# A change to a kernel

A Trainium2 kernel in raw Bass for eight cores. Each change is traced through the code before it is run; then its result is given, and at the end why.

## The inputs

From the reference program:

~~~python
kernel_name = 'mk_decoder_preln_d1_seqx_r4_022de9'
~~~

The reference program's inputs, by name, type and shape, before any split over the cores:

~~~text
x: float32 [4, 512, 1024]
ctx_4096: float32 [4, 64, 1024]
mask_SxS2_bk0: bool [512, 64]
L0_attn_ln_w: float32 [1024]
L0_attn_ln_b: float32 [1024]
L0_attn_Wq: float32 [1024, 1024]
L0_attn_Wk: float32 [256, 1024]
L0_attn_Wv: float32 [256, 1024]
L0_attn_Wo: float32 [1024, 1024]
L0_xattn_w_q: float32 [1024, 1024]
L0_xattn_w_k: float32 [256, 1024]
L0_xattn_w_v: float32 [256, 1024]
L0_xattn_w_out: float32 [1024, 1024]
L0_ffn_route_w: float32 [8, 1024]
L0_ffn_A: float32 [8, 16, 1024]
L0_ffn_Bw: float32 [8, 1024, 16]
~~~

## The kernel

This version passes the check below. Parts that the changes do not touch are left out, as marked.

~~~python
from contextlib import ExitStack
import concourse.bass as bass
from concourse import mybir
F32 = mybir.dt.float32
F16 = mybir.dt.float16
BF16 = mybir.dt.bfloat16
I32 = mybir.dt.int32
U8 = mybir.dt.uint8
ACT = mybir.ActivationFunctionType
ALU = mybir.AluOpType
AX = mybir.AxisListType
CORES = 8
P = 128
B, S, D = 4, 512, 1024
HALVES = CORES // B
SQ = S // HALVES
C = 64
H, G, DH = 32, 8, 32
R = H // G
E, LR = 8, 16
NT = S // P
QT = SQ // P
KC = D // P
KV = G * DH
EPS = 1e-5
QB = 127.0
MAGIC = 1.5 * 2.0**23
SHRINK = 1.0 / 64
# ... lines 29 to 35 left out
STEPS = HP * NT
LATE = KC * D // 2
class Chain:
    def __init__(self, eng, sem):
        self.eng, self.sem, self.n = eng, sem, 0
    def link(self, ins):
        self.n += 1
        ins.then_inc(self.sem, 1)
        self.eng.wait_ge(self.sem, self.n)
# ... lines 45 to 49 left out
def rsqrt(eng, ch, out, v, tmp, iters=3):
# ... lines 51 to 60 left out
def half_stats(eng, ch, parts, tile, n):
    ins = eng.bn_stats(parts[:, 6 * n:6 * n + 6], tile[:, n * S:(n + 1) * S])
# ... lines 63 to 67 left out
def norm_factors(dve, ch, norm, t):
    own = slice(t, t + 1)
    v, r = norm["va"][:, own], norm["rs"][:, own]
    tmp = norm["tmp"][:, own]
    ch.link(dve.tensor_scalar(v, norm["mv"][:, t, 1:2], EPS, None, ALU.add))
# ... lines 73 to 77 left out
    ch.link(dve.tensor_scalar(v, norm["mv"][:, t, 0:1], -1.0, None, ALU.mult))
    return dve.tensor_tensor(v, v, r, ALU.mult)
def normalise(act, z, norm, xt, t):
    return act.activation(z[:, t, :], xt[:, t, :], ACT.Identity, scale=norm["rs"][:, t:t + 1], bias=norm["va"][:, t:t + 1])
def ring_wait(eng, sem, use, ring):
    if use >= ring:
        eng.wait_ge(sem, use - ring + 1)
# ... lines 85 to 91 stand in the diff
WQ, WK, WV, WO = range(4)
ROWS_K, ROWS_O = KV // P, D // P
def spacing(dve, ch, steps, pos, mean, total, size):
    ch.link(dve.tensor_scalar(mean, total, 1.0 / size, None, ALU.mult))
    ch.link(dve.tensor_scalar(steps, pos, mean, None, ALU.mult))
    ch.link(dve.tensor_scalar(steps.bitcast(I32), steps.bitcast(I32), EXPONENT, None, ALU.bitwise_and))
    return dve.tensor_scalar(steps, steps, 1.5, None, ALU.mult)
def round_row(eng, row, step):
    return eng.tensor_scalar(row, row, step, step, ALU.add, ALU.subtract)
def weight_scale(dve, ch, wm, wr, n, total, size):
    ch.link(dve.tensor_scalar(wm[:, n:n + 1], total, 1.0 / size, EPS, ALU.mult, ALU.max))
    return dve.reciprocal(wr[:, n:n + 1], wm[:, n:n + 1])
# ... lines 104 to 107 left out
def project(nc, a, keep):
    ctx = ExitStack()
    with ctx:
        def sb(name, shape, dt):
            return ctx.enter_context(nc.sbuf_tensor("p_" + name, shape, dt))
        def sem(name):
            return ctx.enter_context(nc.semaphore("p_" + name))
        xt, wm, wr, cst, headsK, headsQ, Vs, id16 = (keep[n] for n in ("xt", "wm", "wr", "cst", "headsK", "headsQ", "Vs", "id16"))
        id32, wsum_o, pos_o = keep["id32"], keep["wsum_o"], keep["pos_o"]
        nat_o = rows_of_wo(keep)
        raw_k = sb("raw_k", [P, KC, KV], F32)
        raw_v = sb("raw_v", [P, KC, KV], F32)
        raw_q = sb("raw_q", [P, KC, D], F32)
# ... lines 121 to 127 stand in the diff
        ones = keep["ones"]
        magic = sb("magic", [P, 1], F32)
        junk = sb("junk", [P, 2, D], BF16)
        wsum = sb("wsum", [P, 2], F32)
        wpart = sb("wpart", [P, KC // 2], F32)
        wguess = sb("wguess", [P, 1], F32)
# ... lines 134 to 140 stand in the diff
        y = [y_first[:, 0], y_first[:, 1], turn_s[:, 0], turn_s[:, 1]]
        bn = sb("bn", [P, NT, 12], F32)
        mv = sb("mv", [P, NT, 2], F32)
        va = sb("va", [P, NT], F32)
        held = sb("held", [P, 1], F32)
        rs = sb("rs", [P, NT], F32)
        tmp = sb("tmp", [P, NT], F32)
# ... lines 148 to 174 stand in the diff
        rounded_act, rounded_pool = sem("rounded_act"), sem("rounded_pool")
        rounded = [sem(f"rounded{n}") for n in range(3)]
        clipped = [sem(f"clipped{n}") for n in range(3)]
        limited = [sem(f"limited{n}") for n in range(3)]
        limited_act, limited_dve = sem("limited_act"), sem("limited_dve")
        cos_k, turned_k, k_hi, k_lo = sem("cos_k"), sem("turned_k"), sem("k_hi"), sem("k_lo")
        cos_done, turned, turned_last, hi_done = sem("cos_done"), sem("turned"), sem("turned_last"), sem("hi_done")
        v_hi = sem("v_hi")
        nat_o_in = keep["nat_o_in"]
# ... lines 184 to 187 left out
        KP = KC // 2
# ... lines 189 to 205 left out
        def query_parts(i):
            buf, at = turn_half(i)
            own = own_heads(i)
# ... lines 209 to 214 stand in the diff
            sp.dma_start(raw_v[:], a["wvT"].rearrange("p (k n) -> p k n", k=KC)).then_inc(raw_v_in, 16)
            sp.dma_start(raw_k[:], a["wkT"].rearrange("p (k n) -> p k n", k=KC)).then_inc(raw_k_in, 16)
            for k in range(KC):
                sp.dma_start(raw_q[:, k, :], a["wqT"][:, k * D:(k + 1) * D]).then_inc(raw_q_in[k], 16)
            nat = a["wo_nat"].rearrange("(p j) n -> p j n", p=P)
            for j in range(ROWS_O):
                sp.dma_start(nat_o[j], nat[:, j, :]).then_inc(nat_o_in[j], 16)
        @block.tensor
        def _(pe):
            def total(use, chunks):
# ... lines 225 to 240 stand in the diff
                for k in range(KC):
                    mm = pe.transpose(rows[:, k * P:(k + 1) * P], lnc[:, i, k:k + 1].broadcast_to([P, P]), id32[:])
                mm.then_inc(ln_full, 1)
            pe.wait_ge(fixed, 2)
            pe.wait_ge(guessed_k, 1)
            total(GUESS_K, [wguess[:]])
            pe.wait_ge(summed_v, 1)
            total(TOTAL_V, [wsum[:, 0:1]])
            pe.wait_ge(summed_k, 1)
# ... lines 250 to 260 stand in the diff
            pe.wait_ge(summed_q, KC // 2)
            total(TOTAL_Q, [wpart[:, i:i + 1] for i in range(KC // 2)])
            keep_warm(pe, WARM_QUERIES, psX, Wt[:, 0, 0:P], Wt[:, 0, 0:S])
            for u in range(UNITS_Q):
                n, kp = divmod(u, KP)
# ... lines 266 to 269 left out
                else:
                    pe.wait_ge(limited[WQ], LIMITED_ON_POOL.index(u) + 1)
                if u == KP:
                    pe.wait_ge(kv_free, 1)
                for k in (2 * kp, 2 * kp + 1):
                    for t in range(QT):
                        mm = pe.matmul(psQ[2 * n + t], aT[:, k, t * P:(t + 1) * P],
# ... lines 277 to 293 stand in the diff
            def limit_unit(u):
                act.wait_ge(clipped[WQ], u + 1)
                act.activation(unit_out(u), unit_in(u), ACT.Copy, bias=-MAGIC).then_inc(limited_act, 1)
            def values_high(t):
                act.wait_ge(kv_full, t + 1)
                act.activation(Vs[:, t, :, 0:DH], psA[:, t, KV:2 * KV].rearrange("p (g d) -> p g d", g=G), ACT.Copy,
                               scale=sx[:, t:t + 1]).then_inc(v_hi, 1)
            def keys_high():
                act.wait_ge(turned_k, NT)
                src = turn_c[:, 0].rearrange("p (t g d) -> p (t g) d", t=NT, g=G)
                dst = headsK.rearrange("p t g (a d) -> p (t g) a d", a=3)[:, :, 0:2, :]
                act.activation(dst, bc(src, 2, 2), ACT.Copy).then_inc(k_hi, 1)
            def queries_high(i):
# ... lines 307 to 310 left out
                buf, at = turn_half(i)
                src = turn_c[:, buf, at].rearrange("p (h d) -> p h d", d=DH)
                dst = own_heads(i).rearrange("p h (a d) -> p h a d", a=3)[:, :, 0:3:2, :]
                act.activation(dst, bc(src, 2, 2), ACT.Copy).then_inc(hi_done, 1)
            def add_pair(w, total):
                return act.activation(junk[:].rearrange("p a n -> p (a n)"), w.rearrange("p k n -> p (k n)"), ACT.Abs, accum_out=total)
            def sum_wq(i):
                for k in (2 * i, 2 * i + 1):
                    act.wait_ge(raw_q_in[k], 16)
                if i >= 1:
                    act.wait_ge(summed_q, i)
# ... lines 322 to 360 stand in the diff
                    scale_unit(u)
                if u in (1, 2, 4, 6):
                    values_high((1, 2, 4, 6).index(u))
                if u - 1 in LIMITED_ON_ACT:
                    limit_unit(u - 1)
# ... lines 366 to 385 stand in the diff
            def limit(n, w, dst):
                pool.wait_ge(clipped[n], 1)
                pool.tensor_scalar(dst, w, 1.0, -MAGIC, ALU.mult, ALU.add).then_inc(limited[n], 1)
            def scale_unit(u):
                w = unit_in(u)
                pool.tensor_scalar(w, w, wr[:, WQ:WQ + 1], MAGIC, ALU.mult, ALU.add).then_inc(rounded_pool, 1)
            def limit_unit(u):
                pool.wait_ge(clipped[WQ], u + 1)
                pool.tensor_scalar(unit_out(u), unit_in(u), 1.0, -MAGIC, ALU.mult, ALU.add).then_inc(limited[WQ], 1)
            def turn_keys(t):
                pool.wait_ge(cos_k, t + 1)
                own = slice(t * KV, (t + 1) * KV)
                pool.tensor_tensor(turn_c[:, 0, own], turn_c[:, 0, own], turn_s[:, 0, own], ALU.add).then_inc(turned_k, 1)
            def keys_low():
                pool.wait_ge(k_hi, 1)
                k_ = headsK.rearrange("p t g c -> p (t g) c")
                pool.tensor_tensor(k_[:, :, 2 * DH:], turn_c[:, 0].rearrange("p (h d) -> p h d", d=DH), k_[:, :, 0:DH],
                                   ALU.subtract).then_inc(k_lo, 1)
            def turn_queries(i):
                pool.wait_ge(cos_done, i + 1)
                buf, at = turn_half(i)
                pool.tensor_tensor(turn_c[:, buf, at], turn_c[:, buf, at], turn_s[:, buf, at], ALU.add).then_inc(turned, 1)
            def queries_low(i):
# ... lines 409 to 427 stand in the diff
            scale_unit(5)
            limit_unit(1)
            limit_unit(2)
# ... lines 431 to 445 left out
        def _(dve):
            ch = Chain(dve, dve_links)
            dve.memset(magic[:], MAGIC).then_inc(fixed, 1)
            dve.memset(ones[:], 1.0).then_inc(fixed, 1)
            dve.memset(Vs[:, :, :, DH:DH + 1], 1.0)
            dve.wait_ge(ident_in, 16)
            ch.link(dve.tensor_copy(id16[:], id32[:]))
            def stats(t):
                dve.wait_ge(x_in[t], 16)
                tile_stats(dve, ch, mv[:, t, :], bn[:, t, :], xt[:, t, :], held[:, 0:1])
# ... lines 456 to 462 stand in the diff
                ch.link(dve.tensor_scalar(rs[:].bitcast(I32), va[:].bitcast(I32), -0.5, RSQRT_SEED, ALU.mult, ALU.add))
                for _ in range(3):
# ... lines 465 to 477 stand in the diff
                else:
                    ch.link(ins)
            def largest(t):
                add_bias(t)
                ins = dve.tensor_reduce(am[:, t:t + 1], y[t], AX.X, ALU.max, apply_absolute_value=True)
                if t % 2 == 1:
                    ch.link(ins)
            def token_scales(i):
# ... lines 486 to 492 stand in the diff
                dve.reciprocal(wr[:, n:n + 1], wm[:, n:n + 1]).then_inc(scaled[n], 1)
            def clip(n, w):
                return dve.tensor_scalar(w, w, MAGIC + 1, MAGIC - 1, ALU.min, ALU.max).then_inc(clipped[n], 1)
            def clip_unit(u):
# ... lines 497 to 499 left out
                    dve.wait_ge(rounded_act, u - sum(v < u for v in SCALED_ON_POOL) + 1)
                clip(WQ, unit_in(u))
# ... lines 502 to 518 stand in the diff
            stats(1)
            weigh_centred(0)
            weigh_centred(1)
# ... lines 522 to 529 stand in the diff
            dve.wait_ge(total_read, GUESS_K + 1)
            ch.link(dve.tensor_scalar(step_k[:], pos_k[:], guess[:], None, ALU.mult))
# ... lines 532 to 551 stand in the diff
                    turn_keys(u - 3)
            for i in range(HALF_TURNS):
                buf, at = turn_half(i)
# ... lines 555 to 567 stand in the diff
                    lower, whole, upper = query_parts(i)
                    dve.tensor_tensor(lower, whole, upper, ALU.subtract)
# ... lines 570 to 580 left out
PIECE = D
RAW_RING = 3
UP = 64.0
NE = E * LR
# ... lines 585 to 591 stand in the diff
def dve_chunks(h):
    return 2 if h % 2 == 1 and h < HP * KC // (2 * KC - 2) or h in (HP - 4, HP - 3, HP - 1) else 1
def attend(nc, a, keep, parts):
    ctx = ExitStack()
    with ctx:
        def sb(name, shape, dt):
            return ctx.enter_context(nc.sbuf_tensor("a_" + name, shape, dt))
        def pb(name, shape, dt=F32):
            return ctx.enter_context(nc.psum_tensor("a_" + name, shape, dt))
        def sem(name):
            return ctx.enter_context(nc.semaphore("a_" + name))
        xt, Wo, wr, cst, headsK, headsQ, Vs, id16 = (keep[n] for n in ("xt", "Wo", "wr", "cst", "headsK", "headsQ", "Vs", "id16"))
# ... lines 604 to 611 stand in the diff
        cf = sb("cf", [P, KC, 2, C], F32)
        magic = sb("magic", [P, 1], F32)
        att = xt[:, QT:, :]
        st = sb("st", [P, ST_RING, 1 + PAIRS, S], F16)
        pt = sb("pt", [P, 3, NT, S], F32)
        lo = sb("lo", [P, 3, NT, S], F16)
# ... lines 618 to 625 left out
        y = pt[:, 0].rearrange("p c q -> p (c q)").rearrange("p (t n) -> p t n", t=QT)
        qi = lo[:, 0].rearrange("p c q -> p (c q)").rearrange("p (t n) -> p t n", t=QT)
        oT = lo[:, 1].rearrange("p c q -> p (c q)").rearrange("p (t k q) -> p t k q", t=QT, k=KC)
        pt_hi = [pt[:, i].bitcast(BF16).rearrange("p c (q e) -> p c q e", e=2)[:, :, :, 1] for i in range(3)]
        psT = pb("psT", [P, 2 * S], F16)
        psM = [pb(f"psM{i}", [P, S]) for i in range(2)]
        psS = [pb(f"psS{i}", [P, S]) for i in range(2)]
# ... lines 633 to 645 stand in the diff
        s_full, s_free = sem("s_full"), sem("s_free")
        zeroed = sem("zeroed")
# ... lines 648 to 652 left out
        mask_in, ln_scale = sem("mask_in"), sem("ln_scale")
# ... lines 654 to 675 left out
        def _(sp):
            def load(i):
                n, at, cols = pieces[i]
                if i >= RAW_RING:
                    sp.wait_ge(done[i % RAW_RING], i // RAW_RING)
                sp.dma_start(raw[:, i % RAW_RING, 0:cols], a[n][:, at:at + cols]).then_inc(raw_in[i % RAW_RING], 16)
# ... lines 682 to 705 left out
        def _(pe):
# ... lines 707 to 709 left out
            def stack(g, n):
                bank = t_bank("stack", g, n)
# ... lines 712 to 714 left out
                for i in range(2):
                    for t in range(QT):
                        at = (S if n == 0 else 0) + i * SQ + t * P
                        mm = pe.transpose(bank[0:96, at:at + P], headsQ[:, t, R * g + 2 * n + i, :], id16[:])
                mm.then_inc(t_full, 1)
            def rows(w):
                g, pr, t = w // PER_G, w // NT % PAIRS, w % NT
                pe.wait_ge(t_free, t_place["stack", g, pr] + 1)
                bank, ring = bank_of(w)
# ... lines 724 to 726 left out
            def max_rows(g):
                pe.wait_ge(m_free, PER_G * (g + 1))
                bank = t_bank("max", g)
# ... lines 730 to 738 left out
            def scores(step):
# ... lines 740 to 744 left out
                elif step == PER_G - NT:
                    pe.wait_ge(t_free, t_place["max", 0] + 1)
                elif step % PER_G == 0:
                    pe.wait_ge(max_row[g % 2], 16 * PAIRS * ((g + 1) // 2))
                ring_wait(pe, s_free, step, 2)
                pe.matmul(psS[step % 2][:], st[0:97, g % ST_RING, 0, c * P:(c + 1) * P], st[0:97, g % ST_RING, 1 + pr, :],
                          start=True, stop=True).then_inc(s_full, 1)
            def weigh(h, t):
                g = h // PAIRS
                if t == 0:
                    pe.wait_ge(lo_dve, h + 1)
                    pe.wait_ge(lo_pool, h + 1)
                    ring_wait(pe, o_free, h, 2)
                q = slice(t * P, (t + 1) * P)
                bank = O[h % 2]
# ... lines 760 to 765 left out
            def project_context(step):
                if step == CTX_AT:
                    pe.wait_ge(ctx_in, 64)
                    pe.wait_ge(wo_scaled, 1)
                wk, wv = (whole[n][:].rearrange("p (k n) -> p k n", k=KC) for n in ("wk", "wv"))
                share = range(3 * KC * (step - CTX_AT) // CTX_STEPS, 3 * KC * (step - CTX_AT + 1) // CTX_STEPS)
                for i, k in (divmod(n, KC) for n in share):
                    if i < 2:
                        mm = pe.matmul(psC[:, i * C:(i + 1) * C], wk[:, k, i * P:(i + 1) * P], cf[:, k, 0, :], start=(k == 0), stop=(k == KC - 1))
                    else:
                        mm = pe.matmul(psC[:, 2 * C:2 * C + KV], cf[:, k].rearrange("p a c -> p (a c)"), wv[:, k, :],
                                       start=(k == 0), stop=(k == KC - 1))
# ... lines 778 to 784 stand in the diff
            stack(1, 0)
            max_rows(0)
# ... lines 787 to 790 left out
            for step in range(STEPS):
# ... lines 792 to 802 left out
                    stack(g + 3, STACK_AT[i])
                if h >= 2:
# ... lines 805 to 813 stand in the diff
            for h in range(HP - 2, HP):
                for t in range(NT):
                    weigh(h, t)
            keep_warm(pe, WARM_OUT, psS[0], st[0:96, 0, 0, 0:P], st[0:96, 0, 0, :])
            def transpose_out(t):
                pe.wait_ge(o_int, t + 1)
                bank = t_bank("out", t)
                for k in range(KC):
                    mm = pe.transpose(bank[:, k * P:(k + 1) * P], qi[:, t, k * P:(k + 1) * P], id16[:])
                mm.then_inc(t_full, 1)
            transpose_out(0)
            for t in range(QT):
                pe.wait_ge(t_free, t_place["out", t] + 1)
                for n in range(2):
                    use = STEPS + 2 * t + n
                    ring_wait(pe, m_free, use, 2)
# ... lines 830 to 836 left out
        def _(act):
            def lay_stack(g, n):
                act.wait_ge(t_full, t_place["stack", g, n] + 1)
                first, num = ((0, 2), (2, 1))[n]
                act.activation(st[0:96, g % ST_RING, first:first + num, :].rearrange("p a q -> p (a q)"), psT[0:96, 0:num * S],
                               ACT.Copy).then_inc(t_free, 1)
            def lay_max(g):
                act.wait_ge(t_full, t_place["max", g] + 1)
                if g == 0:
                    for pr in range(PAIRS):
                        act.activation(st[96:97, 0, 1 + pr, :], psT[0:1, pr * S:(pr + 1) * S],
                                       ACT.Copy).then_inc(t_free if pr == PAIRS - 1 else max_laid, 1)
                    return
                act.activation(ms[:, g % 2, :], psT[0:PAIRS, 0:S], ACT.Copy).then_inc(t_free, 1)
            def exps(step):
                h, c = divmod(step, NT)
# ... lines 853 to 859 stand in the diff
                act.activation(parts[n][0][:, at:at + cols], raw[:, i % RAW_RING, 0:cols], ACT.Copy, scale=UP).then_inc(split_hi, 1)
            def sum_wo(j):
                act.wait_ge(nat_o_round, j + 1)
                if j >= 2:
                    act.wait_ge(summed_o, j - 1)
                act.activation(junk[:, j % 2, :], nat_o[j], ACT.Abs, accum_out=wsum_o[:, 1 + j:2 + j]).then_inc(summed_o, 1)
            def scale_piece(i):
                w = raw[:, i % RAW_RING, :]
                wait_piece(act, i)
                if i == rounds[0]:
                    act.wait_ge(wo_scaled, 1)
                act.activation(w, w, ACT.Identity, scale=wr[:, WO:WO + 1], bias=magic[:]).then_inc(scaled, 1)
# ... lines 872 to 898 left out
            act.activation(y[:, 1, :], att[:, 1, :], ACT.Identity, scale=osq[:, 1:2], bias=magic[:]).then_inc(o_magic, 1)
            for t in range(QT):
                act.wait_ge(t_full, t_place["out", t] + 1)
                act.activation(oT[:, t], psT[:].rearrange("p (k q) -> p k q", k=KC), ACT.Copy).then_inc(t_free, 1)
            act.wait_ge(ctx_full, 1)
            act.activation(ctx_kv[:], psC[:, 0:2 * C + KV], ACT.Copy)
            act.wait_ge(ln_scale, 1)
            normalise(act, z, norm, xt, 0)
        @block.gpsimd
        def _(pool):
            for i, part in enumerate(kB + vB):
                pool.memset(part[:], 0.0).then_inc(zeroed, 1)
            pool.wait_ge(zeroed, 4)
            pool.memset(vB[0][0:C, :, 0, DH:DH + 1], 1.0).then_inc(zeroed, 1)
# ... lines 913 to 922 stand in the diff
                    pool.wait_ge(s_free, step + 1)
                    ins = pool.tensor_tensor(lo[:, h % 3, c, :], pt[:, h % 3, c, :], pt_hi[h % 3][:, c, :], ALU.subtract)
                    if c == NT - 1:
                        ins.then_inc(lo_pool, 1)
                for i in pieces_at(step - 2):
                    if i in rounds:
                        _, at, cols = pieces[i]
                        pool.wait_ge(clipped, rounds.index(i) + 1)
                        pool.tensor_scalar(Wo[:, at:at + cols], raw[:, i % RAW_RING, :], 1.0, -MAGIC, ALU.mult,
                                           ALU.add).then_inc(done[i % RAW_RING], 1)
        @block.vector
        def _(dve):
            ch = Chain(dve, dve_links)
            dve.memset(magic[:], MAGIC).then_inc(fixed, 1)
# ... lines 937 to 941 left out
            def low(h, c):
                dve.wait_ge(s_free, NT * h + c + 1)
                ins = dve.tensor_tensor(lo[:, h % 3, c, :], pt[:, h % 3, c, :], pt_hi[h % 3][:, c, :], ALU.subtract)
                if c == dve_chunks(h) - 1:
                    ins.then_inc(lo_dve, 1)
            def divide(h):
# ... lines 948 to 950 left out
                dve.tensor_tensor(dst, O[h % 2][:, :, 0:DH].rearrange("p (i t) d -> p i t d", i=2),
                                  bc(rc[:, h % 2, :].rearrange("p (i t) -> p i t", i=2), 3, DH), ALU.mult).then_inc(o_free, 1)
            def split_low(i):
                n, at, cols = pieces[i]
                dve.wait_ge(split_hi, splits.index(i) + 1)
                dve.scalar_tensor_tensor(parts[n][1][:, at:at + cols], raw[:, i % RAW_RING, 0:cols], UP, parts[n][0][:, at:at + cols],
                                         ALU.mult, ALU.subtract).then_inc(done[i % RAW_RING], 1)
            def clip_piece(i):
# ... lines 959 to 966 stand in the diff
                maxima(w)
            dve.wait_ge(mask_in, 16)
            dve.tensor_scalar(mb[:], mk[:], -MASKED, MASKED, ALU.mult, ALU.add)
            for step in range(STEPS):
# ... lines 971 to 973 left out
                    maxima(w)
                if h >= 1 and c < dve_chunks(h - 1):
# ... lines 976 to 984 stand in the diff
                    dve.tensor_reduce(oam2[:], att[:, :, 0:2 * DH * EARLY_PAIRS], AX.X, ALU.max, apply_absolute_value=True)
                for i in pieces_at(step - 1):
# ... lines 987 to 999 left out
            dve.tensor_scalar(osq[:], osq[:], cst[:, 2:3], None, ALU.mult).then_inc(o_scale, 1)
            dve.wait_ge(o_scale, 1)
            ch.link(dve.tensor_scalar(y[:, 0, :], att[:, 0, :], osq[:, 0:1], MAGIC, ALU.mult, ALU.add))
            for t in range(QT):
                if t == 1:
                    dve.wait_ge(o_magic, 1)
                dve.tensor_scalar(qi[:, t, :], y[:, t, :], MAGIC, QB, ALU.subtract, ALU.min).then_inc(o_int, 1)
            ch.link(dve.tensor_scalar(osx[:], oam[:], cst[:, 3:4], None, ALU.mult))
            def add_residual(t, n):
                use = STEPS + 2 * t + n
                half = xt[:, t, n * S:(n + 1) * S]
                dve.wait_ge(m_full, use + 1)
                dve.scalar_tensor_tensor(half, psM[use % 2][:], osx[:, t:t + 1], half, ALU.mult, ALU.add).then_inc(m_free, 1)
# ... lines 1013 to 1018 left out
            va, rs = norm["va"][:], norm["rs"][:]
            ch.link(dve.tensor_scalar(va, norm["mv"][:, :, 1], EPS, None, ALU.add))
            rsqrt(dve, ch, rs, va, norm["tmp"][:])
            ch.link(dve.tensor_scalar(va, norm["mv"][:, :, 0], -1.0, None, ALU.mult))
# ... lines 1023 to 1027 left out
NH = 2 * R
# ... lines 1029 to 1032 left out
def finish(nc, a, keep, parts, out):
    ctx = ExitStack()
    with ctx:
        def sb(name, shape, dt):
            return ctx.enter_context(nc.sbuf_tensor("b_" + name, shape, dt))
        def pb(name, shape, dt=F32):
            return ctx.enter_context(nc.psum_tensor("b_" + name, shape, dt))
        def sem(name):
            return ctx.enter_context(nc.semaphore("b_" + name))
# ... lines 1042 to 1054 left out
        for r in range(R):
            own = slice(r * DH, (r + 1) * DH)
# ... lines 1057 to 1059 left out
        for i in range(2):
            own = slice(i * C, (i + 1) * C)
# ... lines 1062 to 1064 left out
        xt = keep["xt"]
# ... lines 1066 to 1084 left out
        psX = [pb(f"psX{i}", [P, S]) for i in range(2)]
        psQ = [pb(f"psQ{i}", [P, S]) for i in range(2)]
        psW = [pb(f"psW{i}", [P, S]) for i in range(2)]
        psC = pb("psC", [P, NH, C])
        psV = pb("psV", [P, S])
        O = psV[:, 0:4 * 2 * (DH + 1)].rearrange("p (a h c) -> p a h c", a=4, h=2)
# ... lines 1091 to 1095 left out
        ln_scale, z_ready = sem("ln_scale"), sem("z_ready")
# ... lines 1097 to 1338 left out
        def _(dve):
# ... lines 1340 to 1351 left out
                tile_stats(dve, ch, norm["mv"][:, t, :], norm["bn"][:, t, :], xt[:, t, :], held[:])
# ... lines 1353 to 1385 left out
            def route(t):
                dve.wait_ge(q_full, q_exp(t) + 1)
                bank = psQ[q_exp(t) % 2]
# ... lines 1389 to 1398 left out
            for i, (src, hi, lower) in enumerate(context_parts):
                dve.wait_ge(ctx_hi, i + 1)
                ins = dve.tensor_tensor(lower, src, hi, ALU.subtract)
# ... lines 1402 to 1439 left out
def build(nc, a, out):
    ctx = ExitStack()
    with ctx:
        def sb(name, shape, dt):
            return ctx.enter_context(nc.sbuf_tensor(name, shape, dt))
# ... lines 1445 to 1447 left out
        keep = {
            "xt": sb("xt", [P, NT, D], F32),
            "Wo": sb("Wo", [P, KC * D], F16),
            "wm": sb("wm", [P, 4], F32),
            "wr": sb("wr", [P, 4], F32),
            "cst": sb("cst", [P, 4], F32),
            "id16": sb("id16", [P, P], F16),
            "id32": sb("id32", [P, P], F32),
            "ones": sb("ones", [P, P], F32),
# ... lines 1457 to 1462 stand in the diff
            "headsQ": heads[:, ends[0]:ends[1]].rearrange("p (t h c) -> p t h c", t=QT, h=H),
            "Vs": heads[:, ends[1]:ends[2]].rearrange("p (t g c) -> p t g c", t=NT, g=G),
        }
        project(nc, a, keep)
        keep["z"] = sb("z", [P, QT, D], F32)
        keep["norm"] = {n: sb(n, [P, QT] + shape, F32) for n, shape in (("bn", [12]), ("mv", [2]), ("va", []), ("rs", []), ("tmp", []))}
# ... lines 1469 to 1476 left out
def kernel(x, ctx_4096, mask_SxS2_bk0, L0_attn_ln_w, L0_attn_ln_b, L0_attn_Wq, L0_attn_Wk, L0_attn_Wv, L0_attn_Wo,
# ... lines 1478 to 1512 left out
    for core in range(CORES):
        b, half = divmod(core, HALVES)
        own = slice(half * SQ, (half + 1) * SQ)
# ... lines 1516 to 1525 left out
~~~

## The check

Each version is built for the chip and then run in the instruction-level simulator with its race detector on. The run must end, and the outputs must be finite and agree with the reference within bounds. A version can fail by a data race, a semaphore race, a deadlock, NaN or inf, wrong values, a read of memory that it has not written, or a refusal by the build. The simulator fills memory that was never written with NaN and refuses most reads of bytes that still belong to an earlier tile.

## Change 1, to the kernel above

~~~diff
--- before.py
+++ after.py
@@ -85,7 +85,7 @@
 def keep_warm(pe, num, bank, lhs, rhs):
     for _ in range(num):
         pe.matmul(bank[:], lhs, rhs, start=True, stop=True)
-WARM_QUERIES, WARM_OUT, WARM_NORM = 8, 10, 24
+WARM_KEYS, WARM_QUERIES, WARM_OUT, WARM_NORM = 10, 8, 10, 24
 WARM_PROJECT = 24
 WARM_TURN = (5, 7)
 WARM_EXPERT = (19, 2, 2)
@@ -121,7 +121,6 @@
         nat_k = sb("nat_k", [P, ROWS_K, D], F32)
         Wt = sb("Wt", [P, KC, 2 * KV + D], F16)
         lnc = sb("lnc", [P, 2, KC], F32)
-        lnw = sb("lnw", [P, D], F32)
         cs = sb("cs", [P, NT, DH], F32)
         sn = sb("sn", [P, NT, DH], F32)
         pos_k = sb("pos_k", [P, ROWS_K], F32)
@@ -134,7 +133,7 @@
         guess = sb("guess", [P, 1], F32)
         step_k = sb("step_k", [P, ROWS_K], F32)
         y_first = sb("y", [P, 2, D], F32)
-        qi = sb("qi", [P, 2, D], F16)
+        step_o = keep["step_o"]
         aT = sb("aT", [P, KC, S], F16)
         turn_c = sb("turn_c", [P, 2, D], F32)
         turn_s = sb("turn_s", [P, 2, D], F32)
@@ -148,27 +147,27 @@
         am = sb("am", [P, NT], F32)
         sq = sb("sq", [P, NT], F32)
         sx = sb("sx", [P, NT], F32)
+        sx_k = sb("sx_k", [P, NT], F32)
+        sx_q = sb("sx_q", [P, QT], F32)
         psA = ctx.enter_context(nc.psum_tensor("p_psA", [P, 4, S], F32))
         psT = [ctx.enter_context(nc.psum_tensor(f"p_psT{i}", [P, S], F32)) for i in range(2)]
         psX = ctx.enter_context(nc.psum_tensor("p_psX", [P, S], F32))
-        psW = ctx.enter_context(nc.psum_tensor("p_psW", [P, 4], F32))
-        turned_act = [bank[:].bitcast(F16) for bank in psT]
+        psW = ctx.enter_context(nc.psum_tensor("p_psW", [P, 5], F32))
         lnw_rows = psA[:, 0:2].rearrange("p a n -> p (a n)")
         lnb_rows = psA[:, 2:4].rearrange("p a n -> p (a n)")
         psQ = [psT[0][:], psT[1][:], psX[:], psA[:, 0]]
-        GUESS_K, TOTAL_V, TOTAL_K, TOTAL_Q = range(4)
+        GUESS_K, TOTAL_V, TOTAL_K, TOTAL_Q, GUESS_O = range(5)
         x_in = [sem(f"x_in{t}") for t in range(NT)]
         ident_in, ln_in, angles_in, pos_k_in, pos_o_in = sem("ident_in"), sem("ln_in"), sem("angles_in"), sem("pos_k_in"), sem("pos_o_in")
         nat_k_in, raw_k_in, raw_v_in = sem("nat_k_in"), sem("raw_k_in"), sem("raw_v_in")
         raw_q_in = [sem(f"raw_q_in{k}") for k in range(KC)]
         fixed = sem("fixed")
-        ln_full, lnw_laid, ln_scale = sem("ln_full"), sem("lnw_laid"), sem("ln_scale")
-        xhat, xw, ln_read = sem("xhat"), sem("xw"), sem("ln_read")
-        tok_scale, q_magic, q_int = sem("tok_scale"), sem("q_magic"), sem("q_int")
+        ln_full, ln_read = sem("ln_full"), sem("ln_read")
+        tok_scale, q_magic = sem("tok_scale"), sem("q_magic")
         t_full, t_free = sem("t_full"), sem("t_free")
         kv_full, kv_free = sem("kv_full"), sem("kv_free")
         q_full = sem("q_full")
-        guessed_k, nat_k_round = sem("guessed_k"), sem("nat_k_round")
+        guessed_k, guessed_o, nat_k_round = sem("guessed_k"), sem("guessed_o"), sem("nat_k_round")
         summed_k, summed_v, summed_q = sem("summed_k"), sem("summed_v"), sem("summed_q")
         totalled, total_read = sem("totalled"), sem("total_read")
         scaled = [sem(f"scaled{n}") for n in range(3)]
@@ -209,6 +208,9 @@
             return own[:, :, DH:2 * DH], turn_c[:, buf, at].rearrange("p (h d) -> p h d", d=DH), own[:, :, 0:DH]
         @block.sync
         def _(sp):
+            sp.dma_start(id32[:], a["ident"]).then_inc(ident_in, 16)
+            sp.dma_start(lnc[:, 0, :], a["ln_w"]).then_inc(ln_in, 16)
+            sp.dma_start(lnc[:, 1, :], a["ln_b"]).then_inc(ln_in, 16)
             for t in range(NT):
                 sp.dma_start(xt[:, t, :], a["x"][t * P:(t + 1) * P, :]).then_inc(x_in[t], 16)
             sp.dma_start(nat_k[:], a["wk_nat"].rearrange("(p j) n -> p j n", p=P)).then_inc(nat_k_in, 16)
@@ -225,16 +227,18 @@
                 if use == TOTAL_V:
                     pe.wait_ge(total_read, 1)
                 elif use >= TOTAL_K:
-                    pe.wait_ge(scaled[(WV, WK)[use - TOTAL_K]], 1)
+                    pe.wait_ge(scaled[(WV, WK, WQ)[use - TOTAL_K]], 1)
                 for i, src in enumerate(chunks):
                     mm = pe.matmul(psW[:, use:use + 1], ones[:], src, start=(i == 0), stop=(i == len(chunks) - 1))
                 mm.then_inc(totalled, 1)
             def transpose_act(t):
-                pe.wait_ge(q_int, t + 1)
-                ring_wait(pe, t_free, t, 2)
-                for k in range(KC):
-                    mm = pe.transpose(turned_act[t % 2][:, k * P:(k + 1) * P], qi[:, t % 2, k * P:(k + 1) * P], id16[:])
-                mm.then_inc(t_full, 1)
+                pe.wait_ge(q_magic, t + 1)
+                for n in range(2):
+                    ring_wait(pe, t_free, 2 * t + n, 2)
+                    for j in range(KP):
+                        k = KP * n + j
+                        mm = pe.transpose(psT[n][:, j * P:(j + 1) * P], y[t][:, k * P:(k + 1) * P], id32[:])
+                    mm.then_inc(t_full, 1)
             pe.wait_ge(ident_in, 16)
             pe.wait_ge(ln_in, 32)
             for i, rows in enumerate((lnw_rows, lnb_rows)):
@@ -250,11 +254,12 @@
             total(TOTAL_K, [wsum[:, 1:2]])
             for t in range(NT):
                 transpose_act(t)
+            keep_warm(pe, WARM_KEYS, psX, ones[:].bitcast(F16)[:, 0:P], Wt[:, 0, 0:S])
             pe.wait_ge(ln_read, 1)
             pe.wait_ge(limited[WK], 1)
             pe.wait_ge(limited[WV], 1)
             for t in range(NT):
-                pe.wait_ge(t_free, t + 1)
+                pe.wait_ge(t_free, 2 * t + 2)
                 for k in range(KC):
                     mm = pe.matmul(psA[:, t], aT[:, k, t * P:(t + 1) * P], Wt[:, k, 0:2 * KV], start=(k == 0), stop=(k == KC - 1))
                 mm.then_inc(kv_full, 1)
@@ -277,17 +282,17 @@
                                        Wt[:, k, 2 * KV + n * S:2 * KV + (n + 1) * S], start=(k == 0), stop=(k == KC - 1))
                         if k == KC - 1:
                             mm.then_inc(q_full, 1)
+            pe.wait_ge(guessed_o, 1)
+            total(GUESS_O, [wsum_o[:, 0:1]])
             pe.wait_ge(cos_done, 1)
             keep_warm(pe, WARM_PROJECT, psT[0], Wt[:, 0, 0:P], Wt[:, 0, 0:S])
         @block.scalar
         def _(act):
-            def to_integers(t):
-                act.wait_ge(tok_scale, t // 2 + 1)
-                act.activation(y[t], y[t], ACT.Identity, scale=sq[:, t:t + 1], bias=magic[:]).then_inc(q_magic, 1)
             def lay_act(t):
-                act.wait_ge(t_full, t + 1)
-                act.activation(aT[:, :, t * P:(t + 1) * P], turned_act[t % 2].rearrange("p (k q) -> p k q", k=KC),
-                               ACT.Copy).then_inc(t_free, 1)
+                for n in range(2):
+                    act.wait_ge(t_full, 2 * t + n + 1)
+                    act.activation(aT[:, KP * n:KP * n + KP, t * P:(t + 1) * P], psT[n][:].rearrange("p (k q) -> p k q", k=KP),
+                                   ACT.Copy, bias=-MAGIC).then_inc(t_free, 1)
             def scale_unit(u):
                 w = unit_in(u)
                 act.activation(w, w, ACT.Identity, scale=wr[:, WQ:WQ + 1], bias=magic[:]).then_inc(rounded_act, 1)
@@ -322,39 +327,27 @@
                 else:
                     act.wait_ge(summed_k, 1)
                 add_pair(raw_q[:, 2 * i:2 * i + 2, :], wpart[:, i:i + 1]).then_inc(summed_q, 1)
-            act.dma_start(id32[:], a["ident"]).then_inc(ident_in, 16)
-            act.dma_start(lnc[:, 0, :], a["ln_w"]).then_inc(ln_in, 16)
-            act.dma_start(lnc[:, 1, :], a["ln_b"]).then_inc(ln_in, 16)
             act.dma_start(pos_k[:], a["pos_k"]).then_inc(pos_k_in, 16)
             act.dma_start(cs[:], a["cos"].rearrange("(t p) d -> p t d", p=P)).then_inc(angles_in, 16)
             act.dma_start(sn[:], a["sin"].rearrange("(t p) d -> p t d", p=P)).then_inc(angles_in, 16)
             act.dma_start(pos_o[:], a["pos_o"]).then_inc(pos_o_in, 16)
             act.wait_ge(fixed, 2)
-            act.wait_ge(ln_full, 1)
-            act.activation(lnw[:], lnw_rows, ACT.Copy).then_inc(lnw_laid, 1)
             act.wait_ge(nat_k_in, 16)
             add_pair(nat_k[:], wguess[:]).then_inc(guessed_k, 1)
-            act.wait_ge(ln_scale, 1)
-            for t in range(2, NT):
-                act.activation(y[t], xt[:, t, :], ACT.Identity, scale=rs[:, t:t + 1], bias=va[:, t:t + 1]).then_inc(xhat, 1)
             act.wait_ge(raw_v_in, 16)
             act.wait_ge(guessed_k, 1)
             add_pair(raw_v[:], wsum[:, 0:1]).then_inc(summed_v, 1)
             act.wait_ge(nat_k_round, ROWS_K)
             act.wait_ge(summed_v, 1)
             add_pair(nat_k[:], wsum[:, 1:2]).then_inc(summed_k, 1)
-            to_integers(0)
-            to_integers(1)
             sum_wq(0)
             lay_act(0)
+            sum_wq(1)
             lay_act(1)
-            to_integers(2)
-            to_integers(3)
-            sum_wq(1)
+            sum_wq(2)
             lay_act(2)
+            sum_wq(3)
             lay_act(3)
-            sum_wq(2)
-            sum_wq(3)
             act.wait_ge(scaled[WQ], 1)
             for u in range(UNITS_Q):
                 if u not in SCALED_ON_POOL:
@@ -366,20 +359,15 @@
             act.wait_ge(pos_o_in, 16)
             act.wait_ge(nat_o_in[0], 16)
             act.wait_ge(summed_q, KC // 2)
-            act.activation(junk[:, 0, :], nat_o[0], ACT.Abs, accum_out=wsum_o[:, 0:1])
+            act.activation(junk[:, 0, :], nat_o[0], ACT.Abs, accum_out=wsum_o[:, 0:1]).then_inc(guessed_o, 1)
             keys_high()
             for i in range(HALF_TURNS):
                 queries_high(i)
         @block.gpsimd
         def _(pool):
-            def scale_ln(t):
-                pool.wait_ge(xhat, t - 1)
-                pool.tensor_tensor(y[t], y[t], lnw[:], ALU.mult).then_inc(xw, 1)
-            def to_halves(t):
-                pool.wait_ge(q_magic, t + 1)
-                if t >= 2:
-                    pool.wait_ge(t_full, t - 1)
-                pool.tensor_scalar(qi[:, t % 2, :], y[t], MAGIC, QB, ALU.subtract, ALU.min).then_inc(q_int, 1)
+            def to_integers(t):
+                pool.wait_ge(tok_scale, t // 2 + 1)
+                pool.tensor_scalar(y[t], y[t], sq[:, t:t + 1], MAGIC, ALU.mult, ALU.add).then_inc(q_magic, 1)
             def divide(n, w):
                 pool.wait_ge(scaled[n], 1)
                 pool.tensor_scalar(w, w, wr[:, n:n + 1], MAGIC, ALU.mult, ALU.add).then_inc(rounded[n], 1)
@@ -409,19 +397,16 @@
                 pool.wait_ge(hi_done, i + 1)
                 lower, whole, upper = query_parts(i)
                 pool.tensor_tensor(lower, whole, upper, ALU.subtract)
-            pool.wait_ge(lnw_laid, 1)
-            for t in range(2, NT):
-                scale_ln(t)
             pool.wait_ge(raw_v_in, 16)
             divide(WV, raw_v[:])
-            to_halves(0)
-            to_halves(1)
             pool.wait_ge(raw_k_in, 16)
             divide(WK, raw_k[:])
+            to_integers(0)
+            to_integers(1)
             limit(WV, raw_v[:], Wt[:, :, KV:2 * KV])
-            to_halves(2)
-            to_halves(3)
             limit(WK, raw_k[:], Wt[:, :, 0:KV])
+            to_integers(2)
+            to_integers(3)
             pool.wait_ge(scaled[WQ], 1)
             scale_unit(3)
             limit_unit(0)
@@ -456,7 +441,6 @@
             def weigh_centred(t):
                 if t == 0:
                     dve.wait_ge(ln_full, 2)
-                    dve.wait_ge(lnw_laid, 1)
                 dve.scalar_tensor_tensor(y[t], xt[:, t, :], mv[:, t, 0:1], lnw_rows, ALU.subtract, ALU.mult)
             def ln_factors():
                 ch.link(dve.tensor_scalar(va[:], mv[:, :, 1], 1.0 + EPS, EPS * EPS, ALU.mult, ALU.add))
@@ -465,13 +449,8 @@
                     ch.link(dve.scalar_tensor_tensor(tmp[:], rs[:], -0.5, rs[:], ALU.mult, ALU.mult))
                     ch.link(dve.tensor_tensor(tmp[:], tmp[:], va[:], ALU.mult))
                     ch.link(dve.scalar_tensor_tensor(rs[:], tmp[:], 1.5, rs[:], ALU.add, ALU.mult))
-                dve.scalar_tensor_tensor(va[:], mv[:, :, 0], -1.0, rs[:], ALU.mult, ALU.mult).then_inc(ln_scale, 1)
             def add_bias(t):
-                if t < 2:
-                    ins = dve.scalar_tensor_tensor(y[t], y[t], rs[:, t:t + 1], lnb_rows, ALU.mult, ALU.add)
-                else:
-                    dve.wait_ge(xw, t - 1)
-                    ins = dve.tensor_tensor(y[t], y[t], lnb_rows, ALU.add)
+                ins = dve.scalar_tensor_tensor(y[t], y[t], rs[:, t:t + 1], lnb_rows, ALU.mult, ALU.add)
                 if t == NT - 1:
                     ins.then_inc(ln_read, 1)
                     dve.wait_ge(ln_read, 1)
@@ -486,7 +465,7 @@
                 own = slice(2 * i, 2 * i + 2)
                 ch.link(dve.tensor_scalar(am[:, own], am[:, own], EPS, 1.0 / QB, ALU.max, ALU.mult))
                 dve.reciprocal(sq[:, own], am[:, own]).then_inc(tok_scale, 1)
-                dve.tensor_scalar(sx[:, own], am[:, own], SHRINK, None, ALU.mult)
+                ch.link(dve.tensor_scalar(sx[:, own], am[:, own], SHRINK, None, ALU.mult))
             def scale_of(n, use, size):
                 dve.wait_ge(totalled, use + 1)
                 ch.link(dve.tensor_scalar(wm[:, n:n + 1], psW[:, use:use + 1], 1.0 / size, EPS, ALU.mult, ALU.max))
@@ -502,17 +481,16 @@
                 if u in LIMITED_ON_DVE:
                     dve.wait_ge(clipped[WQ], u + 1)
                     dve.tensor_scalar(unit_out(u), unit_in(u), MAGIC, None, ALU.subtract).then_inc(limited_dve, 1)
-            def turn(src, width, t, buf, at):
+            def turn(src, width, scale, t, buf, at):
                 n, hd = width // DH, DH // 2
                 src = src.rearrange("p (h d) -> p h d", d=DH)
                 c_, s_ = (b_[:, buf, at:at + width].rearrange("p (h d) -> p h d", d=DH) for b_ in (turn_c, turn_s))
-                scale = sx[:, t:t + 1]
                 dve.scalar_tensor_tensor(c_, src, scale, bc(cs[:, t, :], 1, n), ALU.mult, ALU.mult)
                 dve.scalar_tensor_tensor(s_[:, :, 0:hd], src[:, :, hd:DH], scale, bc(sn[:, t, 0:hd], 1, n), ALU.mult, ALU.mult)
                 return dve.scalar_tensor_tensor(s_[:, :, hd:DH], src[:, :, 0:hd], scale, bc(sn[:, t, hd:DH], 1, n), ALU.mult, ALU.mult)
             def turn_keys(t):
                 dve.wait_ge(v_hi, t + 1)
-                turn(psA[:, t, 0:KV], KV, t, 0, t * KV).then_inc(cos_k, 1)
+                turn(psA[:, t, 0:KV], KV, sx_k[:, t:t + 1], t, 0, t * KV).then_inc(cos_k, 1)
                 dve.scalar_tensor_tensor(Vs[:, t, :, DH + 1:], psA[:, t, KV:2 * KV].rearrange("p (g d) -> p g d", g=G),
                                          sx[:, t:t + 1], Vs[:, t, :, 0:DH], ALU.mult, ALU.subtract).then_inc(kv_free, 1)
             stats(0)
@@ -522,8 +500,6 @@
             stats(2)
             stats(3)
             ln_factors()
-            dve.wait_ge(ln_scale, 1)
-            largest(0)
             dve.wait_ge(pos_k_in, 16)
             dve.wait_ge(totalled, GUESS_K + 1)
             dve.tensor_scalar(guess[:], psW[:, GUESS_K:GUESS_K + 1], 1.0 / (D * KV), None, ALU.mult).then_inc(total_read, 1)
@@ -532,20 +508,27 @@
             ch.link(dve.tensor_scalar(step_k[:].bitcast(I32), step_k[:].bitcast(I32), EXPONENT, None, ALU.bitwise_and))
             ch.link(dve.tensor_scalar(step_k[:], step_k[:], 1.5, None, ALU.mult))
             for j in range(ROWS_K):
-                dve.tensor_scalar(nat_k[:, j, :], nat_k[:, j, :], step_k[:, j:j + 1], step_k[:, j:j + 1], ALU.add, ALU.subtract).then_inc(nat_k_round, 1)
+                round_row(dve, nat_k[:, j, :], step_k[:, j:j + 1]).then_inc(nat_k_round, 1)
+            largest(0)
             largest(1)
             token_scales(0)
             scale_of(WV, TOTAL_V, D * KV)
+            weigh_centred(2)
+            weigh_centred(3)
+            scale_of(WK, TOTAL_K, D * KV)
             largest(2)
-            scale_of(WK, TOTAL_K, D * KV)
-            largest(3)
-            token_scales(1)
             dve.wait_ge(rounded[WV], 1)
             clip(WV, raw_v[:])
             dve.wait_ge(rounded[WK], 1)
             clip(WK, raw_k[:])
+            largest(3)
+            token_scales(1)
+            dve.wait_ge(scaled[WK], 1)
+            ch.link(dve.tensor_scalar(sx_k[:], sx[:], wm[:, WK:WK + 1], 1.0 / SHRINK, ALU.mult, ALU.mult))
             dve.wait_ge(angles_in, 32)
             scale_of(WQ, TOTAL_Q, D * D)
+            dve.wait_ge(scaled[WQ], 1)
+            ch.link(dve.tensor_scalar(sx_q[:], sx[:, 0:QT], wm[:, WQ:WQ + 1], DH**-0.5 / SHRINK, ALU.mult, ALU.mult))
             for u in range(UNITS_Q):
                 clip_unit(u)
                 if u >= 3 and u < 7:
@@ -555,13 +538,14 @@
                 if i == 2:
                     dve.wait_ge(k_lo, 1)
                 dve.wait_ge(q_full, i + 1)
-                turn(psQ[i], S, i % QT, buf, at.start).then_inc(cos_done, 1)
+                turn(psQ[i], S, sx_q[:, i % QT:i % QT + 1], i % QT, buf, at.start).then_inc(cos_done, 1)
                 if i == HALF_TURNS - 1:
                     dve.wait_ge(cos_done, i + 1)
                     dve.tensor_tensor(turn_c[:, buf, at], turn_c[:, buf, at], turn_s[:, buf, at], ALU.add).then_inc(turned_last, 1)
-            dve.tensor_scalar(cst[:, 0:1], wm[:, WK:WK + 1], wm[:, WQ:WQ + 1], DH**-0.5 / SHRINK**2, ALU.mult, ALU.mult)
             ch.link(dve.tensor_scalar(cst[:, 1:2], wm[:, WV:WV + 1], 1.0 / SHRINK, None, ALU.mult))
             dve.tensor_scalar(cst[:, 2:3], cst[:, 1:2], QB, None, ALU.mult)
+            dve.wait_ge(totalled, GUESS_O + 1)
+            spacing(dve, ch, step_o[:], pos_o[:], guess[:], psW[:, GUESS_O:GUESS_O + 1], D * P)
             for i in range(HALF_TURNS):
                 if low_on_dve(i):
                     dve.wait_ge(hi_done, i + 1)
@@ -585,7 +569,7 @@
 SPLITS = (("wq", KC * D - LATE), ("ra", KC * (NE + E)))
 STREAM = (("wq", KC * D - LATE), ("ra", KC * (NE + E)), ("woT", KC * D))
 STREAM_STEPS = STEPS - 4
-SUMS_EARLY, SUM_STEPS, TOTAL_AT = 3, (1, 3, 5, 7, 9), 12
+ROUNDS_EARLY, SUMS_EARLY, SUM_STEPS, TOTAL_AT = 4, 3, (1, 3, 5, 7, 9), 12
 WHOLE = (("wk", KC * KV), ("wv", KC * KV), ("bw", D))
 CTX_AT, CTX_STEPS = STEPS // 4, STEPS * 3 // 4 - 1
 EARLY_PAIRS = HP - 4
@@ -604,8 +588,7 @@
         kB, vB, ctx_kv = keep["kB"], keep["vB"], keep["ctx_kv"]
         whole, z, norm, mb = (keep[n] for n in ("whole", "z", "norm", "mb"))
         wm, wsum_o, nat_o, nat_o_in = keep["wm"], keep["wsum_o"], rows_of_wo(keep), keep["nat_o_in"]
-        step_o = sb("step_o", [P, ROWS_O], F32)
-        guess_o = sb("guess_o", [P, 1], F32)
+        step_o = keep["step_o"]
         junk = sb("junk", [P, 2, D], BF16)
         mk = sb("mk", [P, QT, C], U8)
         held = sb("held", [P, 1], F32)
@@ -633,13 +616,13 @@
         psC = pb("psC", [P, S])
         psO = [pb(f"psO{i}", [P, S]) for i in range(2)]
         first_banks = psM + psO + psS
-        wo_sums = psC[:, 2 * C + KV:2 * C + KV + 2]
+        wo_sum = psC[:, 2 * C + KV:2 * C + KV + 1]
         O = [bank[:, 0:NT * (DH + 1)].rearrange("p (t c) -> p t c", t=NT) for bank in psO]
         fixed = sem("fixed")
         raw_in = [sem(f"raw_in{i}") for i in range(RAW_RING)]
         scaled, clipped, split_hi = sem("scaled"), sem("clipped"), sem("split_hi")
         done = [sem(f"done{i}") for i in range(RAW_RING)]
-        wo_total, spaced_o, nat_o_round, summed_o, wo_scaled = (sem(n) for n in ("wo_total", "spaced_o", "nat_o_round", "summed_o", "wo_scaled"))
+        wo_total, nat_o_round, summed_o, wo_scaled = (sem(n) for n in ("wo_total", "nat_o_round", "summed_o", "wo_scaled"))
         ctx_in, whole_in, ctx_full = sem("ctx_in"), sem("whole_in"), sem("ctx_full")
         t_full, t_free = sem("t_full"), sem("t_free")
         m_full, m_free = sem("m_full"), sem("m_free")
@@ -778,7 +761,6 @@
                 if step == CTX_AT + CTX_STEPS - 1:
                     mm.then_inc(ctx_full, 1)
             stack(0, 0)
-            pe.matmul(wo_sums[:, 0:1], keep["ones"][:], wsum_o[:, 0:1], start=True, stop=True).then_inc(wo_total, 1)
             stack(0, 1)
             for w in range(PER_G):
                 rows(w)
@@ -805,9 +787,8 @@
                     weigh(h - 2, c)
                 if step == TOTAL_AT:
                     pe.wait_ge(summed_o, ROWS_O)
-                    pe.wait_ge(spaced_o, 1)
                     for j in range(ROWS_O):
-                        mm = pe.matmul(wo_sums[:, 1:2], keep["ones"][:], wsum_o[:, 1 + j:2 + j], start=(j == 0), stop=(j == ROWS_O - 1))
+                        mm = pe.matmul(wo_sum, keep["ones"][:], wsum_o[:, 1 + j:2 + j], start=(j == 0), stop=(j == ROWS_O - 1))
                     mm.then_inc(wo_total, 1)
                 if CTX_AT <= step < CTX_AT + CTX_STEPS:
                     project_context(step)
@@ -853,7 +834,7 @@
                 if h >= 3 and c == 0:
                     act.wait_ge(pv_done, h - 2)
                 act.wait_ge(s_full, step + 1)
-                act.activation(pt[:, h % 3, c, :], psS[step % 2][:], ACT.Exp, scale=cst[:, 0:1]).then_inc(s_free, 1)
+                act.activation(pt[:, h % 3, c, :], psS[step % 2][:], ACT.Exp).then_inc(s_free, 1)
             def split_high(i):
                 n, at, cols = pieces[i]
                 wait_piece(act, i)
@@ -913,10 +894,6 @@
             pool.wait_ge(zeroed, 5)
             pool.memset(vB[0][C:P, :, 1, DH:DH + 1], 1.0).then_inc(zeroed, 1)
             pool.wait_ge(zeroed, 6)
-            pool.wait_ge(spaced_o, 1)
-            for j in range(ROWS_O):
-                pool.wait_ge(nat_o_in[j], 16)
-                round_row(pool, nat_o[j], step_o[:, j:j + 1]).then_inc(nat_o_round, 1)
             for step in range(STEPS):
                 h, c = divmod(step, NT)
                 if c >= dve_chunks(h):
@@ -959,8 +936,11 @@
                 w = raw[:, i % RAW_RING, :]
                 dve.wait_ge(scaled, rounds.index(i) + 1)
                 dve.tensor_scalar(w, w, MAGIC + 1, MAGIC - 1, ALU.min, ALU.max).then_inc(clipped, 1)
-            dve.wait_ge(wo_total, 1)
-            spacing(dve, ch, step_o[:], keep["pos_o"][:], guess_o[:], wo_sums[:, 0:1], D * P).then_inc(spaced_o, 1)
+            def round_wo(j):
+                dve.wait_ge(nat_o_in[j], 16)
+                round_row(dve, nat_o[j], step_o[:, j:j + 1]).then_inc(nat_o_round, 1)
+            for j in range(ROUNDS_EARLY):
+                round_wo(j)
             for w in range(PER_G):
                 maxima(w)
             for w in range(PER_G, FIRST):
@@ -976,9 +956,11 @@
                     low(h - 1, c)
                 if h >= 3 and c == 2:
                     divide(h - 3)
+                if step < ROWS_O - ROUNDS_EARLY:
+                    round_wo(ROUNDS_EARLY + step)
                 if step == TOTAL_AT:
-                    dve.wait_ge(wo_total, 2)
-                    weight_scale(dve, ch, wm, wr, WO, wo_sums[:, 1:2], D * D).then_inc(wo_scaled, 1)
+                    dve.wait_ge(wo_total, 1)
+                    weight_scale(dve, ch, wm, wr, WO, wo_sum, D * D).then_inc(wo_scaled, 1)
                     dve.tensor_scalar(cst[:, 3:4], wm[:, WO:WO + 1], 1.0 / QB, None, ALU.mult)
                 if step == STEPS - 5:
                     dve.wait_ge(o_free, EARLY_PAIRS)
@@ -1457,6 +1439,7 @@
             "late": [sb(f"wq_late_{p}", [P, LATE], F16) for p in ("hi", "lo")],
             "wsum_o": sb("wsum_o", [P, 1 + ROWS_O], F32),
             "pos_o": sb("pos_o_rows", [P, ROWS_O], F32),
+            "step_o": sb("step_o", [P, ROWS_O], F32),
             "nat_o_in": [ctx.enter_context(nc.semaphore(f"nat_o_in{j}")) for j in range(ROWS_O)],
             "heads": heads,
             "headsK": heads[:, 0:ends[0]].rearrange("p (t g c) -> p t g c", t=NT, g=G),
~~~

### Trace

1. Hunks, in diff order.
- Constants: `WARM_KEYS = 10`.
- Project buffers: `lnw` and `qi` go, `step_o = keep["step_o"]` comes, and `sx_k`, `sx_q` are added. `psW` becomes [P, 5] with `GUESS_O = 4`. `turned_act` goes.
- Semaphores: `lnw_laid`, `ln_scale`, `xhat`, `xw`, `q_int` go; `guessed_o` comes.
- SP: takes the DMAs of `id32` and `lnc`.
- PE: fp32 transposes of `y` in two halves, new waits on `t_free`, a `keep_warm` over `Wt[:, 0, 0:S]`, and a `GUESS_O` total.
- ACT: `lay_act` by halves with `bias=-MAGIC`; the normalisation work goes; `guessed_o` is incremented.
- Pool: `to_integers` replaces `scale_ln` and `to_halves`.
- DVE: all four tiles are weighted alike; scales are folded into `sx_k` and `sx_q`; `cst[:, 0:1]` goes; `spacing` moves here.
- Attend: `wo_sum` is one column, `Exp` has no scale, and Wo rounding moves from Pool to DVE.
- Build: `step_o` becomes a kept tensor.

2. Layer norm on DVE. `weigh_centred(0)` waits `ln_full` 2, so both row pairs in `psA` are complete. `weigh_centred(2)` and `(3)` run later on the same queue. They write y[2], y[3], which are `turn_s` halves, and nothing wrote these before. Each instruction has one PSUM tensor (`lnw_rows`), one SBUF tensor and a pointer scalar, which is legal under the Trainium skill's PSUM page.
Is y[2] settled when `add_bias(2)` reads it? Between them stands `scale_of(WK, ...)` with a `ch.link`, a wait on a later instruction of the same in-order engine. Yes. `add_bias(3)` comes after more links, and its `ln_read` increment follows every read of `lnw_rows` and `lnb_rows`. PE waits `ln_read` before the key matmuls overwrite `psA`. The removed final `va` served only ACT's removed activation; `rs` ends with a link.

3. Quantisation. `token_scales(i)` increments `tok_scale` on `sq`'s reciprocal. Pool waits `t // 2 + 1`: 1 for tiles 0 and 1, 2 for tiles 2 and 3. It forms y*sq + MAGIC in place. The absolute-maximum reduce of that tile was covered by a link before, so no reader remains.
Does dropping `min QB` change values? The largest magnitude is about 127 times rounding error near 1e-7, and adding MAGIC rounds that to 127. Values hold.

4. Transposes. PE waits `q_magic >= t + 1`. Half n puts four 128-column transposes, 512 fp32, into `psT[n]`: exactly one bank, with dtypes equal (F32 through `id32`). `KP` is 4.
Uses are 2t+n. Uses 0 and 1 do not wait. Use 2 waits `t_free` 1, which is the copy of `psT[0]`; use 3 waits 2; use 7 waits 6, the copy of use 5, also in `psT[1]`. ACT waits `t_full` 1 to 8 in the same order. Each key tile waits `t_free` 2t+2: 2, 4, 6, 8. After 8, both banks are free for `psQ[0]` and `psQ[1]`. ACT reads one bank only after its group's completion, so no bank meets two engines. Subtracting MAGIC in ACT's fp32 multiply-add is exact for integers, and integers to 127 fit F16.

5. `keep_warm(pe, WARM_KEYS, psX, ones[:].bitcast(F16)[:, 0:P], Wt[:, 0, 0:S])` stands ahead of `pe.wait_ge(limited[WK], 1)` and `limited[WV]`. Columns 0 to 511 of `Wt` are exactly the key and value weights that Pool writes. Does PE read them while Pool writes, or before?
The Pool order is `limit(WV)`, `limit(WK)`, `to_integers(2)`, `to_integers(3)`. PE has already passed `q_magic >= 4` in `transpose_act(3)`, and the fourth increment comes from `to_integers(3)`. The skill's GPSIMD page says that a core starts instruction N+1 after finishing its share of N, and that completion needs all eight cores with writes drained. So the fourth increment implies that both limits landed. The kernel's `lo_pool`, incremented only on Pool's last chunk, rests on the same order. The read is ordered and the bytes are written.
`ones` as F16 gives 0 and 1.875, finite. `psX` has no reader yet.

6. `psW`. `total` for `GUESS_O` indexes `(WV, WK, WQ)[2]`, so it waits `scaled[WQ]`, after DVE's read of column 3. TOTAL_K and TOTAL_Q keep their entries. `totalled` reaches 1, 2, 3, 4, 5; DVE waits `GUESS_O + 1` = 5. PE writes nothing to that bank afterwards in this phase.
`pos_o` reaches DVE through ACT's wait on `pos_o_in`, then `guessed_o`, then `totalled`. `wsum_o[:, 0:1]` is covered by `guessed_o`. `guess` is rewritten after its linked readers.

7. Cycles in project. ACT: the `nat_k` guess, V sum, rounded K sum, then `sum_wq` and `lay_act` alternately. DVE: guess, two rounding rows, tiles 0 and 1, `scale_of(WV)`, `scale_of(WK)`, tile 2, clips, tile 3. Pool: both divides, integers 0 and 1, both limits, integers 2 and 3.
DVE's `scaled[WV]` needs ACT's V sum only. `scale_of(WK)` needs `nat_k_round`, already issued. The clips need Pool's divides, and these need only `scaled` and their DMAs. `to_integers(2)` needs `tok_scale` 2, which follows the clips, and the limits ahead of it need only the clips. TOTAL_Q comes after the key matmuls, while ACT's four query sums need DMAs and `summed_k` plus lays already fed by PE. PE's wait on `guessed_o` follows all query matmuls, and ACT reaches it after its units without needing anything later from PE. No cycle.

8. Scales. Keys now carry sx*wmK/SHRINK and queries sx*wmQ*DH^-0.5/SHRINK, whose product is the old product times old `cst[:, 0:1]`. `Exp` drops that scale, and the row maximum is formed in the same new units. `sx_k` is linked before `turn_keys`, `sx_q` before the turns. ACT's `values_high` reads `sx` after `scaled[WQ]`, issued after every `sx` write. Some of the lines that fill the maximum rows are left out, but scores and maximum share one scale in the printed matmul.

9. Attend. `round_wo(0..3)` runs ahead of the maxima and waits only on `nat_o_in`. Steps 0 to 3 round rows 4 to 7, and 4 + 4 = 8 = ROWS_O. `SUMS_EARLY` is 3, and sums 3 to 7 fall at steps 1, 3, 5, 7, 9. Sum 3 needs row 3, done early; sum 4 at step 3 needs DVE step 0; sum 7 at step 9 needs DVE step 3. PE's `summed_o` 8 at step 12 is met, then `wo_total` 1 and DVE's wait for 1. CTX work waits `wo_scaled` before reusing bank `psC`.
`step_o` is written at project's end; the block boundary lines are left out, yet `cst` crosses it likewise unlinked and the `p_` memory is released there. `step_o` is 32 bytes per partition while project loses 8 KiB.

10. Remaining names: no printed line still uses `lnw`, `qi`, `turned_act`, `spaced_o` or `guess_o`. The riskiest new access is the warm read of `Wt` in step 5, closed by `pe.wait_ge(q_magic, t + 1)` at t = 3 with Pool's order of limits before `to_integers(3)`. No fault was found; the forecast is that the version passes.

Verdict before the run: it passes the check (chance of passing: 86 in 100).

### Result

The version passed the check. It also gave the right result on a Trainium2 chip.

## Why change 1 passed

A near version failed with a data race:

~~~text
RaceCondition: Single-core race (core 0)
READ(p_sx) without proper synchronization with prior op WRITE(p_sx) which is DVE instruction #61, but this READ is only synchronized with DVE instructions through #59.
Prior Instruction I-522 : DVE TensorScalarPtr out=[dt.float32@p_sx_set+2:[[4, 128], [1, 2]]] in=[dt.float32@p_am_set+2:[[4, 128], [1, 2]], 0.015625] op0=AluOpType.mult reverse0=False op1=AluOpType.bypass reverse1=False apply_transpose=False is_tensor_scalar_addr=False is_scalar_tensor_tensor=False is_tensor_tensor_scan=False negate_second_output=False 
[cut]
~~~

From that version to this one:

~~~diff
--- before.py
+++ after.py
@@ -466,5 +466,5 @@
                 ch.link(dve.tensor_scalar(am[:, own], am[:, own], EPS, 1.0 / QB, ALU.max, ALU.mult))
                 dve.reciprocal(sq[:, own], am[:, own]).then_inc(tok_scale, 1)
-                dve.tensor_scalar(sx[:, own], am[:, own], SHRINK, None, ALU.mult)
+                ch.link(dve.tensor_scalar(sx[:, own], am[:, own], SHRINK, None, ALU.mult))
             def scale_of(n, use, size):
                 dve.wait_ge(totalled, use + 1)
~~~

The change moves the dequantisation scale into `sx_k` and `sx_q`, so `sx` gains an earlier reader on DVE: `ch.link(dve.tensor_scalar(sx_k[:], sx[:], wm[:, WK:WK + 1], ...))`. Soon before it, in program order, `token_scales(1)` writes `sx[:, 2:4]`. Apart from the link on that write, the only wait printed between them is `dve.wait_ge(scaled[WK], 1)`, and that increment belongs to an earlier `weight_scale`-like step, `scale_of(WK, TOTAL_K, D * KV)`, issued before `largest(2)`. It says nothing about a later `sx` write.

The line that keeps the read right is `ch.link(dve.tensor_scalar(sx[:, own], am[:, own], SHRINK, None, ALU.mult))`: the engine waits for that write's own increment before it goes on. The Trainium skill's VectorE page states the rule: the drain after an operation does not make a same-engine read-after-write safe, and a semaphore does.

The near version lacks only that link. Its message names the write as a DVE `TensorScalarPtr` to `p_sx_set+2`, two elements, factor 0.015625, which is `SHRINK` on tile pair 1. That write is DVE instruction #61, while the read of `p_sx` is synchronised only through #59. The message does not print the reader, but of the printed reads of `sx[:, 2:4]` only the `sx_k` product has no wait on a later DVE instruction before it; every other one follows that product's own link or `scaled[WQ]`.

The trace in hindsight. The forecast was right. Step 8 came closest to deciding it, but closed the key scale by its own link towards `turn_keys` and left the `sx` write to `sx_k` read unexamined; step 1 also passed over the added link in `token_scales`. Its claim that `values_high` reads `sx` after every write holds even without that link: `scaled[WQ]` is raised on the completion of a later instruction of the in-order engine, and the version before the change passed with that same read and an unlinked `sx` write. Step 10 says that no printed line still uses `qi`, which is false as written: the attend phase has its own `qi`, a view of `lo[:, 0]`, and only the project buffer of that name is gone. Step 9 says project "loses 8 KiB": `lnw` is 4096 bytes and `qi` another 4096, 8192 in all, less 24 bytes for `sx_k` and `sx_q` (16 and 8, padding aside). The result settles the doubts over left-out lines in steps 8 and 9.

To carry over. When a change adds a reader of a small per-partition scale on the Vector engine that wrote it, check that a wait on that write or on a later compute instruction of that engine, or an explicit drain, stands before the read, rather than only a wait on an earlier instruction.
